# Degree row-sum reduction moved partly to the vector engine, and the final epilogue's per-tile vector work reordered into a software pipeline

A Trainium2 kernel in raw Bass, reviewed for correctness before it was run.

## The reference

~~~python
import numpy as np
import jax
import jax.numpy as jnp
def _softmax(x, axis=-1):
    return jax.nn.softmax(x, axis=axis)
def _gelu(x):
    return jax.nn.gelu(x, approximate=True)
def _silu(x):
    return jax.nn.silu(x)
def _sigmoid(x):
    return jax.nn.sigmoid(x)
def _layernorm(x, axis=-1, eps=1e-05):
    m = jnp.mean(x, axis=axis, keepdims=True)
    v = jnp.var(x, axis=axis, keepdims=True)
    return (x - m) / jnp.sqrt(v + eps)
def _scatter_add(tgt, idx, src, axis=0):
    return tgt.at[idx].add(src)
def _segment_sum(src, seg, n):
    return jax.ops.segment_sum(src, seg, n)
kernel_name = 'mk_adj_resnorm_d2_adj_r2_35a902'
def setup_inputs(seed: int=0):
    np.random.seed(seed)
    _w = jnp.asarray
    def _rec_inputs():
        import jax
        import jax.numpy as jnp
        _gk = jax.random.key(seed)
        x = 7.22e-05 + 1 * jax.random.normal(jax.random.fold_in(_gk, 1), (4096, 256), jnp.float32)
        _w = (1.0 + jnp.arange(4096, dtype=jnp.float32)) ** (-0.5)
        _w = _w / _w.mean()
        _pij = jnp.clip(0.00390625 * _w[:, None] * _w[None, :], 0.0, 1.0)
        _a = jax.random.uniform(jax.random.fold_in(_gk, 2), (4096, 4096)) < _pij
        _a = jnp.logical_or(_a, jnp.eye(4096, dtype=bool))
        _af = _a.astype(jnp.float32)
        _af = _af * jax.random.uniform(jax.random.fold_in(_gk, 3), (4096, 4096), jnp.float32, 0.05, 1)
        adj = _af
        return (x, adj)
    x, adj = _rec_inputs()
    def _L0_gnn_setup():
        import jax, jax.numpy as jnp
        import numpy as np
        N = 8192
        F_IN = 256
        F_OUT = 256
        key = jax.random.key(seed)
        k = jax.random.split(key, 6)
        h = jax.random.normal(k[0], (N, F_IN), dtype=jnp.float32)
        adj = jax.random.uniform(k[1], (N, N), dtype=jnp.float32)
        W_neigh = jax.random.normal(k[2], (F_OUT, F_IN), dtype=jnp.float32) * (1.0 / np.sqrt(F_IN))
        b_neigh = jax.random.normal(k[3], (F_OUT,), dtype=jnp.float32) * 0.01
        W_self = jax.random.normal(k[4], (F_OUT, F_IN), dtype=jnp.float32) * (1.0 / np.sqrt(F_IN))
        b_self = jax.random.normal(k[5], (F_OUT,), dtype=jnp.float32) * 0.01
        return {'h': h, 'adj': adj, 'W_neigh': W_neigh, 'b_neigh': b_neigh, 'W_self': W_self, 'b_self': b_self}
    _L0_gnn_all = _L0_gnn_setup()
    _L0_gnn_in = {k: v for k, v in _L0_gnn_all.items() if k in ('W_neigh', 'b_neigh', 'W_self', 'b_self')}
    del _L0_gnn_all
    def _L1_gnn_setup():
        import jax, jax.numpy as jnp
        import numpy as np
        N = 4096
        DIN = 256
        DOUT = 256
        key = jax.random.key(seed)
        k1, k2, k3 = jax.random.split(key, 3)
        x = jax.random.normal(k1, (N, DIN), dtype=jnp.float32)
        adj = jax.random.uniform(k2, (N, N), dtype=jnp.float32)
        W = jax.random.normal(k3, (DIN, DOUT), dtype=jnp.float32) * (1.0 / np.sqrt(DIN))
        b = jnp.zeros((DOUT,), dtype=jnp.float32)
        return {'x': x, 'adj': adj, 'W': W, 'b': b}
    _L1_gnn_all = _L1_gnn_setup()
    _L1_gnn_in = {k: v for k, v in _L1_gnn_all.items() if k in ('W', 'b')}
    del _L1_gnn_all
    return {'x': x, 'adj': adj, 'L0_gnn_W_neigh': _L0_gnn_in['W_neigh'], 'L0_gnn_b_neigh': _L0_gnn_in['b_neigh'], 'L0_gnn_W_self': _L0_gnn_in['W_self'], 'L0_gnn_b_self': _L0_gnn_in['b_self'], 'L1_gnn_W': _L1_gnn_in['W'], 'L1_gnn_b': _L1_gnn_in['b']}
def reference(x, adj, L0_gnn_W_neigh, L0_gnn_b_neigh, L0_gnn_W_self, L0_gnn_b_self, L1_gnn_W, L1_gnn_b):
    import jax
    import jax.numpy as jnp
    def _L0_gnn_ref(h, adj, W_neigh, b_neigh, W_self, b_self):
        import jax, jax.numpy as jnp
        import numpy as np
        N = 8192
        F_IN = 256
        F_OUT = 256
        deg = jnp.sum(adj, axis=1, keepdims=True) + 1e-05
        adj_norm = adj / deg
        h_neigh = adj_norm @ h
        out = h_neigh @ W_neigh.T + b_neigh + h @ W_self.T + b_self
        return jax.nn.relu(out)
    def _L1_gnn_ref(x, adj, W, b):
        import jax, jax.numpy as jnp
        import numpy as np
        N = 4096
        DIN = 256
        DOUT = 256
        rowsum = adj.sum(axis=1)
        d_inv_sqrt = jnp.where(rowsum > 0, rowsum ** (-0.5), 0.0)
        normalized_adj = d_inv_sqrt[:, None] * adj * d_inv_sqrt[None, :]
        support = normalized_adj @ x
        out = support @ W + b
        return jax.nn.relu(out)
    x = _layernorm(x + _L0_gnn_ref(x, adj, L0_gnn_W_neigh, L0_gnn_b_neigh, L0_gnn_W_self, L0_gnn_b_self), axis=-1)
    x = _layernorm(x + _L1_gnn_ref(x, adj, L1_gnn_W, L1_gnn_b), axis=-1)
    return x
_drawn_inputs = setup_inputs
def setup_inputs(seed=0):
    import zlib
    import numpy as np
    out = dict(_drawn_inputs(seed))
    spreads = {'L1_gnn_b': (0.0, 0.1)}
    factors = {'L0_gnn_b_neigh': 8.0, 'L0_gnn_b_self': 8.0}
    for name, (base, spread) in spreads.items():
        noise = np.random.default_rng([zlib.crc32(name.encode()), seed]).standard_normal(out[name].shape)
        drawn = base * np.exp(spread * noise) if base else spread * noise
        out[name] = jnp.asarray(drawn.astype(out[name].dtype))
    for name, factor in factors.items():
        out[name] = (out[name] * factor).astype(out[name].dtype)
    return out
~~~

## The kernel before

This version passed the check below.

~~~python
import numpy as np
import concourse.bass as bass
from concourse import mybir
from contextlib import ExitStack
N = 4096
F = 256
P = 128
FH = F // P
JT = N // P
IB = 512
NB = N // IB
TB = IB // P
UJ = 2
NU = JT // UJ
UW = UJ * IB
RING = 4
XC = 4
NXC = JT // XC
ZOWN = JT - TB
EPS_DEG = 1e-5
EPS_NORM = 1e-5
TINY = 1e-35
def build(nc, x_nat, xt_in, adj_in, wn_in, bn_in, ws_in, bs_in, w1_in, b1_in, out):
    f32 = mybir.dt.float32
    f32r = mybir.dt.float32r
    ALU = mybir.AluOpType
    ACT = mybir.ActivationFunctionType
    ctx = ExitStack()
    with ctx:
        def sb(name, shape, dt=f32):
            return ctx.enter_context(nc.sbuf_tensor(name, shape, dt))
        def sem(name):
            return ctx.enter_context(nc.semaphore(name))
        x1_dram = nc.dram_tensor("x1_scratch", [NB, TB, P, F], f32, kind="Internal").ap()
        xs = sb("xs", [P, JT, 2, F], f32r)
        zs = sb("zs", [P, ZOWN, 2, F], f32r)
        raw = sb("raw", [P, RING, UW])
        hi = sb("hi", [P, RING, UW], f32r)
        lo = sb("lo", [P, RING, UW], f32r)
        acc = sb("acc", [P, 2, UW])
        st_hi = sb("st_hi", [P, FH, IB], f32r)
        st_lo = sb("st_lo", [P, FH, IB], f32r)
        xt = sb("xt_sb", [P, FH, IB])
        wn = sb("wn_sb", [P, 2, FH, F], f32r)
        ws = sb("ws_sb", [P, 2, FH, F], f32r)
        w1_hi, w1_lo = xs[:, TB], xs[:, TB + 1]
        res = sb("res", [P, TB, F])
        tt = sb("tt", [P, TB, F])
        bias0 = sb("bias0", [P, F])
        bias1 = sb("bias1", [P, F])
        bias_s = sb("bias_s", [P, F])
        ones = sb("ones", [P, 1])
        free_mark = sb("free_mark", [P, 1])
        root_in = sb("root_in", [P, 2 * TB])
        root = sb("root", [P, 2 * TB])
        inv_root = sb("inv_root", [P, 2 * TB])
        newton = sb("newton", [P, 2 * TB])
        rs = root_in[:, TB:2 * TB]
        rstd = inv_root[:, 0:TB]
        pos = sb("pos", [P, TB])
        rdeg = sb("rdeg", [P, TB])
        d_all = sb("d_all", [P, JT])
        d_cur = sb("d_cur", [P, TB])
        stats = sb("stats", [P, TB, 6])
        mv = sb("mv", [P, TB, 2])
        sums = sb("sums", [P, TB])
        nmean = sb("nmean", [P, TB])
        squares = sb("squares", [P, TB])
        nmr = sb("nmr", [P, TB])
        ps_main = [ctx.enter_context(nc.psum_tensor(f"ps_main{i}", [P, FH, IB], f32)) for i in range(2)]
        ps_epi = ctx.enter_context(nc.psum_tensor("ps_epi", [P, TB, 2 * F], f32))
        raw_full = [sem(f"raw_full{s}") for s in range(RING)]
        x_first_full, xh_first, xl_first = sem("x_first_full"), sem("xh_first"), sem("xl_first")
        x_full = [sem(f"x_full{s}") for s in range(2)]
        wn_full, ws_full, w1_full, bias_full = sem("wn_full"), sem("ws_full"), sem("w1_full"), sem("bias_full")
        xt_full, res_full = sem("xt_full"), sem("res_full")
        tt_stored = sem("tt_stored")
        ones_set = sem("ones_set")
        xh_ready, xl_ready = sem("xh_ready"), sem("xl_ready")
        wh_ready, wl_ready = sem("wh_ready"), sem("wl_ready")
        xth_ready, xtl_ready = sem("xth_ready"), sem("xtl_ready")
        h_ready, l_ready, acc_done = sem("h_ready"), sem("l_ready"), sem("acc_done")
        unit_done = sem("unit_done")
        sth_ready, stl_ready = sem("sth_ready"), sem("stl_ready")
        rs_summed, rs_copied = sem("rs_summed"), sem("rs_copied")
        tile_done, tile_read = sem("tile_done"), sem("tile_read")
        root_ready, root_taken = sem("root_ready"), sem("root_taken")
        mean_ready, squares_ready = sem("mean_ready"), sem("squares_ready")
        norm_ready = sem("norm_ready")
        d_ready = sem("d_ready")
        x1_ready, zh_ready, z_ready = sem("x1_ready"), sem("zh_ready"), sem("z_ready")
        half_done, y_ready = sem("half_done"), sem("y_ready")
        dve_chain = sem("dve_chain")
        block = ctx.enter_context(nc.Block())
        def slot(u):
            return u % RING
        def is_last(e):
            return isinstance(e, int) and e == NB - 1
        def is_first(b):
            return isinstance(b, int) and b == 0
        def z_tile(t, e):
            if is_last(e):
                return xs[:, t:t + 1]
            return zs[:, bass.ds(e * TB + t, 1)]
        def moving_weight(layer, part, k):
            if layer == 0:
                return wn[:, part, k, :]
            return (w1_lo if part else w1_hi)[:, k, :]
        def stationary(layer, part, jt, f):
            if layer == 0:
                return xs[:, jt, part, f * P:(f + 1) * P]
            src = zs[:, jt] if jt < ZOWN else xs[:, jt - ZOWN]
            return src[:, part, f * P:(f + 1) * P]
        def layers(eng, one_block, last_epilogue):
            for layer in range(2):
                one_block(layer, 0, 0, None if layer == 0 else (0, NB - 1))
                with eng.Fori(1, NB - 1, 2) as b:
                    one_block(layer, b, 1, (layer, b - 1))
                    one_block(layer, b + 1, 0, (layer, b))
                one_block(layer, NB - 1, 1, (layer, NB - 2))
            last_epilogue((1, NB - 1))
        @block.sync
        def _(sp):
            def load_x(c):
                if c >= 2:
                    sp.wait_ge(xl_ready, c - 1)
                dst = (res, tt)[c % 2]
                sp.dma_start(dst[:, :, :], x_nat[c]).then_inc(x_full[c % 2], 16)
            def load_x_first():
                sp.dma_start(res[:, 0:UJ, :], x_nat[0, :, 0:UJ, :]).then_inc(x_first_full, 16)
            def load_weights():
                sp.dma_start(xt[:, :, 0:F], wn_in).then_inc(wn_full, 16)
                sp.dma_start(xt[:, :, F:2 * F], ws_in).then_inc(ws_full, 16)
                for dst, src in ((bias0, bn_in), (bias_s, bs_in), (bias1, b1_in)):
                    sp.dma_start(dst[:, :], src.rearrange("(a n) -> a n", a=1).to_broadcast([P, F]))\
                      .then_inc(bias_full, 16)
            def load_xt(b, u):
                if u != (6 if is_first(b) else 3):
                    return
                if is_first(b):
                    sp.wait_ge(wl_ready, 2)
                sp.dma_start(xt[:, :, :], xt_in[b]).then_inc(xt_full, 16)
            def load_residual(layer, e):
                if layer == 1:
                    sp.wait_ge(tt_stored, (NB + 1) * 16)
                rows = x_nat[e] if layer == 0 else x1_dram[e].rearrange("t p f -> p t f")
                sp.dma_start(res[:, :, :], rows).then_inc(res_full, 16)
            def one_block(layer, b, parity, epi):
                g0 = b * NU + layer * NB * NU
                for u in range(NU):
                    if epi is None and u == 0:
                        load_x_first()
                    if not (epi is None and u < RING):
                        sp.wait_ge(l_ready, g0 + (u - RING + 1))
                        if layer == 0 or (is_first(b) and u < RING):
                            sp.wait_ge(acc_done, g0 + (u - RING + 1))
                    sp.dma_start(raw[:, slot(u), :], adj_in[b, u]).then_inc(raw_full[slot(u)], 16)
                    if layer == 0:
                        load_xt(b, u)
                    if epi is None:
                        if u == 0:
                            sp.dma_start(res[:, UJ:XC, :], x_nat[0, :, UJ:XC, :]).then_inc(x_full[0], 16)
                        elif u % 2 == 1 and u < NU - 1:
                            load_x((u + 1) // 2)
                        if u == 2:
                            load_weights()
                    elif u == 2:
                        load_residual(*epi)
                        if layer == 1 and is_first(b):
                            sp.dma_start(xt[:, :, 0:F], w1_in).then_inc(w1_full, 16)
            def last_epilogue(epi):
                load_residual(*epi)
                for t in range(TB // 2):
                    sp.wait_ge(y_ready, t + 1)
                    sp.dma_start(out[NB - 1, t], tt[:, t, :]).then_inc(tt_stored, 16)
                sp.wait_ge(tt_stored, (2 * NB + TB) * 16)
            layers(sp, one_block, last_epilogue)
        @block.gpsimd
        def _(pool):
            pool.memset(ones[:, :], 1.0).then_inc(ones_set, 1)
            pool.memset(free_mark[:, :], 0.0).then_inc(tt_stored, 16)
        @block.scalar
        def _(act):
            def split_hi(dst, src):
                return act.activation(dst, src, ACT.Copy)
            def prologue(b, v):
                if v == 9:
                    act.wait_ge(xt_full, (b + 1) * 16)
                    if not is_first(b):
                        act.wait_ge(tile_done, b * TB)
                    split_hi(st_hi[:, :, :], xt[:, :, :]).then_inc(xth_ready, 1)
            def before_unit(n, parity, v):
                if v == 3:
                    act.wait_ge(unit_done, (n + 1) * NU)
                    split_hi(st_hi[:, :, :], ps_main[parity][:, :, :]).then_inc(sth_ready, 1)
            def square_tiles(n, pair):
                act.wait_ge(mean_ready, n * 2 + (pair + 1))
                for t in (2 * pair, 2 * pair + 1):
                    act.activation(ps_epi[:, t, 0:F], tt[:, t, :], ACT.Square, bias=nmean[:, t:t + 1],
                                   accum_out=squares[:, t:t + 1]).then_inc(squares_ready, 1)
            def norm_tile(n, t):
                if t == 0:
                    act.wait_ge(norm_ready, n + 1)
                act.activation(tt[:, t, :], tt[:, t, :], ACT.Identity, bias=nmr[:, t:t + 1],
                               scale=rstd[:, t:t + 1]).then_inc(x1_ready, 1)
            def z_hi(n, e, t):
                act.wait_ge(x1_ready, n * TB + (t + 1))
                act.activation(z_tile(t, e)[:, 0, 0, :], tt[:, t, :], ACT.Copy,
                               scale=d_cur[:, t:t + 1]).then_inc(zh_ready, 1)
            def after_unit(layer, e, v):
                n = e + layer * NB
                if v in (8, 10):
                    square_tiles(n, v // 2 - 4)
                if v == 11:
                    act.wait_ge(root_ready, n + 1)
                    m = 2 * TB if layer == 0 else TB
                    act.activation(root[:, 0:m], root_in[:, 0:m], ACT.Sqrt).then_inc(root_taken, 1)
                if v == 13:
                    norm_tile(n, 0)
                    norm_tile(n, 1)
                    if layer == 0:
                        z_hi(n, e, 0)
                if v == 14:
                    norm_tile(n, 2)
                    norm_tile(n, 3)
                    if layer == 0:
                        z_hi(n, e, 1)
                if v == 15:
                    if layer == 0:
                        z_hi(n, e, 2)
                        z_hi(n, e, 3)
                    act.wait_ge(x1_ready, (n + 1) * TB)
                    dst = (x1_dram if layer == 0 else out)[e]
                    act.dma_start(dst.rearrange("t p f -> p t f"), tt[:, :, :]).then_inc(tt_stored, 16)
            def one_block(layer, b, parity, epi):
                g0 = b * NU + layer * NB * NU
                k0 = b * (NU // RING) + layer * NB * (NU // RING)
                for u in range(NU):
                    if epi is None:
                        if u == 0:
                            act.wait_ge(x_first_full, 16)
                            split_hi(xs[:, 0:UJ, 0, :], res[:, 0:UJ, :]).then_inc(xh_first, 1)
                        elif u == 1 or u % 2 == 0:
                            c = u // 2
                            at = slice(c * XC if c else UJ, (c + 1) * XC)
                            rows = slice(0 if c else UJ, XC)
                            act.wait_ge(x_full[c % 2], 16 * (c // 2 + 1))
                            split_hi(xs[:, at, 0, :], (res, tt)[c % 2][:, rows, :]).then_inc(xh_ready, 1)
                        if u == 5:
                            act.wait_ge(wn_full, 16)
                            split_hi(wn[:, 0], xt[:, :, 0:F]).then_inc(wh_ready, 1)
                            act.wait_ge(ws_full, 16)
                            split_hi(ws[:, 0], xt[:, :, F:2 * F]).then_inc(wh_ready, 1)
                    else:
                        before_unit(epi[1] + epi[0] * NB, 1 - parity, u)
                        if layer == 1 and is_first(b) and u == 6:
                            act.wait_ge(w1_full, 16)
                            split_hi(w1_hi, xt[:, :, 0:F]).then_inc(wh_ready, 1)
                    if layer == 0:
                        prologue(b, u)
                    act.wait_ge(raw_full[slot(u)], (k0 + (u // RING + 1)) * 16)
                    if not (epi is None and u < RING):
                        act.wait_ge(unit_done, g0 + (u - RING + 1))
                    split_hi(hi[:, slot(u), :], raw[:, slot(u), :]).then_inc(h_ready, 1)
                    if epi is not None:
                        after_unit(*epi, u)
            def last_epilogue(epi):
                for f in range(FH):
                    act.wait_ge(half_done, f + 1)
                    split_hi(st_hi[:, f, :], ps_main[1][:, f, :]).then_inc(sth_ready, 1)
                act.wait_ge(root_ready, 2 * NB)
                act.activation(root[:, 0:TB], root_in[:, 0:TB], ACT.Sqrt).then_inc(root_taken, 1)
                act.wait_ge(norm_ready, 2 * NB)
                for t in range(TB // 2, TB):
                    act.activation(tt[:, t, :], tt[:, t, :], ACT.Identity, bias=nmr[:, t:t + 1],
                                   scale=rstd[:, t:t + 1]).then_inc(x1_ready, 1)
                for i, t in enumerate(range(TB // 2, TB)):
                    act.wait_ge(x1_ready, (2 * NB - 1) * TB + i + 1)
                    act.dma_start(out[NB - 1, t], tt[:, t, :]).then_inc(tt_stored, 16)
            layers(act, one_block, last_epilogue)
        LINKS = (4 + 2 * TB + 4, 1 + TB + 4)
        @block.vector
        def _(dve):
            links = [0, 0]
            def link(ins):
                links[0] += 1
                return ins.then_inc(dve_chain, 1)
            def linked():
                dve.wait_ge(dve_chain, links[1] + links[0])
            def split_lo(dst, src, hi_part):
                return dve.tensor_tensor(dst, src, hi_part.bitcast(f32), ALU.subtract)
            def prologue(b, v, p):
                if (v, p) == (9, 1):
                    dve.wait_ge(xth_ready, b + 1)
                    split_lo(st_lo[:, :, :], xt[:, :, :], st_hi[:, :, :]).then_inc(xtl_ready, 1)
            def begin(layer, e):
                links[0], links[1] = 0, e * LINKS[layer] + (NB * LINKS[0] if layer else 0)
            def degrees(e, p):
                if p == 0:
                    dve.wait_ge(rs_summed, e + 1)
                    link(dve.tensor_copy(rs, ps_epi[:, TB - 1, 0:TB]))
                if p == 1:
                    linked()
                    link(dve.tensor_scalar(rdeg[:, :], rs, EPS_DEG, None, ALU.add))
                    dve.tensor_scalar(pos[:, :], rs, 0.0, None, ALU.is_gt).then_inc(rs_copied, 1)
                if p == 2:
                    linked()
                    link(dve.reciprocal(rdeg[:, :], rdeg[:, :]))
                    link(dve.tensor_scalar(rs, rs, TINY, None, ALU.max))
            def scale_product(layer, n, t):
                dve.wait_ge(tile_done, n * TB + (t + 1))
                if t == 0:
                    dve.wait_ge(tt_stored, (n + 1) * 16)
                    linked()
                ins = dve.scalar_tensor_tensor(
                    out=tt[:, t, :], in0=ps_epi[:, t, 0:F], scalar=(rdeg, d_cur)[layer][:, t:t + 1],
                    in1=(bias0, bias1)[layer][:, :], op0=ALU.mult, op1=ALU.add)
                if layer == 0:
                    link(ins)
                else:
                    ins.then_inc(tile_read, 1)
            def add_self(n, t):
                linked()
                dve.tensor_tensor(tt[:, t, :], ps_epi[:, t, F:2 * F], tt[:, t, :], ALU.add)\
                   .then_inc(tile_read, 1)
            def add_residual(n, t):
                if t == 0:
                    dve.wait_ge(res_full, (n + 1) * 16)
                dve.wait_ge(tile_read, n * TB + (t + 1))
                link(dve.scalar_tensor_tensor(out=tt[:, t, :], in0=tt[:, t, :], scalar=0.0, in1=res[:, t, :],
                                              op0=ALU.max, op1=ALU.add, accum_out=sums[:, t:t + 1]))
            def negate_means(pair):
                linked()
                at = slice(2 * pair, 2 * pair + 2)
                dve.tensor_scalar(nmean[:, at], sums[:, at], -1.0 / F, None, ALU.mult).then_inc(mean_ready, 1)
            def root_argument(n):
                dve.wait_ge(squares_ready, (n + 1) * TB)
                dve.tensor_scalar(root_in[:, 0:TB], squares[:, :], 1.0 / F, EPS_NORM, ALU.mult, ALU.add)\
                   .then_inc(root_ready, 1)
            def newton_step(layer, n, step):
                m = 2 * TB if layer == 0 else TB
                r, q, a = inv_root[:, 0:m], newton[:, 0:m], root_in[:, 0:m]
                if step == 0:
                    dve.wait_ge(root_taken, n + 1)
                    link(dve.reciprocal(r, root[:, 0:m]))
                if step == 1:
                    linked()
                    link(dve.scalar_tensor_tensor(out=q, in0=a, scalar=-0.5, in1=r, op0=ALU.mult, op1=ALU.mult))
                if step == 2:
                    linked()
                    link(dve.tensor_tensor(q, q, r, ALU.mult))
                if step == 3:
                    linked()
                    link(dve.scalar_tensor_tensor(out=r, in0=q, scalar=1.5, in1=r, op0=ALU.add, op1=ALU.mult))
            def norm_scales(layer, e):
                linked()
                if layer == 0:
                    r_sum = inv_root[:, TB:2 * TB]
                    dve.tensor_tensor(d_cur[:, :], r_sum, pos[:, :], ALU.mult).then_inc(d_ready, 1)
                    dve.tensor_tensor(d_all[:, bass.ds(e * TB, TB)], r_sum, pos[:, :], ALU.mult)
                dve.tensor_tensor(nmr[:, :], nmean[:, :], rstd, ALU.mult).then_inc(norm_ready, 1)
            def z_lo(n, e, t):
                dve.wait_ge(zh_ready, n * TB + (t + 1))
                z = z_tile(t, e)
                dve.scalar_tensor_tensor(out=z[:, 0, 1, :], in0=tt[:, t, :], scalar=d_cur[:, t:t + 1],
                                         in1=z[:, 0, 0, :].bitcast(f32), op0=ALU.mult,
                                         op1=ALU.subtract).then_inc(z_ready, 1)
            def epilogue(layer, e, parity, v, p):
                n = e + layer * NB
                if (v, p) == (0, 0):
                    begin(layer, e)
                if (v, p) == (3, 0):
                    dve.wait_ge(sth_ready, n + 1)
                    split_lo(st_lo[:, :, :], ps_main[parity][:, :, :], st_hi[:, :, :]).then_inc(stl_ready, 1)
                if v == 4 and layer == 0:
                    degrees(e, p)
                if (v, p) == (4, 0) and layer == 1:
                    link(dve.tensor_copy(d_cur[:, :], d_all[:, bass.ds(e * TB, TB)]))
                if 5 <= v < 5 + TB:
                    if p == 0:
                        scale_product(layer, n, v - 5)
                    if p == 1 and layer == 0:
                        add_self(n, v - 5)
                    if p == 2:
                        add_residual(n, v - 5)
                if v in (7, 9) and p == 1:
                    negate_means((v - 7) // 2)
                if (v, p) == (11, 0):
                    root_argument(n)
                if (v, p) == (11, 2):
                    newton_step(layer, n, 0)
                if v == 12:
                    newton_step(layer, n, p + 1)
                if (v, p) == (13, 0):
                    norm_scales(layer, e)
                if v == 15 and layer == 0:
                    z_lo(n, e, p)
                    if p == 2:
                        z_lo(n, e, 3)
            def one_block(layer, b, parity, epi):
                g0 = b * NU + layer * NB * NU
                def place(u, p):
                    if epi is not None:
                        epilogue(*epi, 1 - parity, u, p)
                    if layer == 0:
                        prologue(b, u, p)
                for u in range(NU):
                    if epi is None:
                        if u == 0:
                            dve.wait_ge(xh_first, 1)
                            split_lo(xs[:, 0:UJ, 1, :], res[:, 0:UJ, :], xs[:, 0:UJ, 0, :]).then_inc(xl_first, 1)
                        elif u == 1 or u % 2 == 0:
                            c = u // 2
                            at = slice(c * XC if c else UJ, (c + 1) * XC)
                            rows = slice(0 if c else UJ, XC)
                            dve.wait_ge(xh_ready, c + 1)
                            split_lo(xs[:, at, 1, :], (res, tt)[c % 2][:, rows, :], xs[:, at, 0, :])\
                                .then_inc(xl_ready, 1)
                        if u == 5:
                            for i, (w, cols) in enumerate(((wn, slice(0, F)), (ws, slice(F, 2 * F)))):
                                dve.wait_ge(wh_ready, i + 1)
                                split_lo(w[:, 1], xt[:, :, cols], w[:, 0]).then_inc(wl_ready, 1)
                        if u == 7:
                            dve.wait_ge(bias_full, 48)
                            dve.tensor_tensor(bias0[:, :], bias0[:, :], bias_s[:, :], ALU.add)
                    elif layer == 1 and is_first(b) and u == 6:
                        dve.wait_ge(wh_ready, 3)
                        split_lo(w1_lo, xt[:, :, 0:F], w1_hi).then_inc(wl_ready, 1)
                    place(u, 0)
                    dve.wait_ge(h_ready, g0 + (u + 1))
                    split_lo(lo[:, slot(u), :], raw[:, slot(u), :], hi[:, slot(u), :]).then_inc(l_ready, 1)
                    place(u, 1)
                    if layer == 0:
                        a = acc[:, parity, :]
                        if u == 0:
                            dve.tensor_copy(a, raw[:, slot(u), :]).then_inc(acc_done, 1)
                        else:
                            dve.wait_ge(acc_done, g0 + u)
                            dve.tensor_tensor(a, a, raw[:, slot(u), :], ALU.add).then_inc(acc_done, 1)
                    place(u, 2)
                assert epi is None or links[0] == LINKS[epi[0]], links
            def last_epilogue(epi):
                layer, e = epi
                n = e + layer * NB
                begin(layer, e)
                link(dve.tensor_copy(d_cur[:, :], d_all[:, e * TB:(e + 1) * TB]))
                for f in range(FH):
                    dve.wait_ge(sth_ready, n + 1 + f)
                    split_lo(st_lo[:, f, :], ps_main[1][:, f, :], st_hi[:, f, :]).then_inc(stl_ready, 1)
                for t in range(TB):
                    scale_product(layer, n, t)
                    add_residual(n, t)
                    linked()
                    link(dve.bn_stats(stats[:, t, :], tt[:, t, :]))
                linked()
                for t in range(TB):
                    last = dve.bn_aggr(mv[:, t, :], stats[:, t, :])
                link(last)
                linked()
                dve.tensor_scalar(root_in[:, 0:TB], mv[:, :, 1], EPS_NORM, None, ALU.add).then_inc(root_ready, 1)
                for step in range(4):
                    newton_step(layer, n, step)
                linked()
                dve.scalar_tensor_tensor(out=nmr[:, :], in0=mv[:, :, 0], scalar=-1.0, in1=rstd,
                                         op0=ALU.mult, op1=ALU.mult).then_inc(norm_ready, 1)
                dve.wait_ge(norm_ready, 2 * NB)
                for t in range(TB // 2):
                    dve.tensor_scalar(tt[:, t, :], tt[:, t, :], rstd[:, t:t + 1], nmr[:, t:t + 1],
                                      ALU.mult, ALU.add).then_inc(y_ready, 1)
            layers(dve, one_block, last_epilogue)
        @block.tensor
        def _(pe):
            def product(ps, rows, weight):
                passes = [(st_hi, 0), (st_hi, 1), (st_lo, 0)]
                for k in range(FH):
                    for q, (st, part) in enumerate(passes):
                        last = pe.matmul(ps, st[:, k, rows], weight(part, k),
                                         start=(k == 0 and q == 0), stop=(k == FH - 1 and q == 2))
                return last
            def prologue(b, u):
                if 9 <= u < 9 + TB:
                    t = u - 9
                    if t == 0:
                        pe.wait_ge(wl_ready, 2)
                        pe.wait_ge(xtl_ready, b + 1)
                    product(ps_epi[:, t, F:2 * F], slice(t * P, (t + 1) * P), lambda part, k: ws[:, part, k, :])
            def epilogue(layer, e, parity, u):
                n = e + layer * NB
                if u == 0 and layer == 0:
                    pe.wait_ge(acc_done, (e + 1) * NU)
                    pe.wait_ge(ones_set, 1)
                    for t in range(TB):
                        for q in range(UJ):
                            at = q * IB + t * P
                            last = pe.matmul(ps_epi[:, TB - 1, t:t + 1], acc[:, parity, at:at + P], ones[:, :],
                                             start=(q == 0), stop=(q == UJ - 1))
                    last.then_inc(rs_summed, 1)
                if 1 <= u < 1 + TB:
                    t = u - 1
                    if t == 0:
                        pe.wait_ge(stl_ready, n + 1)
                    if t == TB - 1 and layer == 0:
                        pe.wait_ge(rs_copied, e + 1)
                    product(ps_epi[:, t, 0:F], slice(t * P, (t + 1) * P),
                            lambda part, k: moving_weight(layer, part, k)).then_inc(tile_done, 1)
            def one_block(layer, b, parity, epi):
                g0 = b * NU + layer * NB * NU
                ps = ps_main[parity]
                for u in range(NU):
                    if epi is None:
                        if u == 0:
                            pe.wait_ge(xl_first, 1)
                        elif u == 1 or u % 2 == 0:
                            pe.wait_ge(xl_ready, u // 2 + 1)
                    if layer == 1 and epi[0] == 0:
                        pe.wait_ge(z_ready, UJ * (u + 1))
                    if layer == 1 and epi[0] == 1 and isinstance(epi[1], int) is False and u == 0:
                        pe.wait_ge(wl_ready, 3)
                    pe.wait_ge(l_ready, g0 + (u + 1))
                    ends = layer == 1 and is_last(b) and u == NU - 1
                    for f, q in [(f, q) for f in range(FH) for q in range(UJ)]:
                        jt = u * UJ + q
                        cols = slice(q * IB, (q + 1) * IB)
                        for i, (part, mov) in enumerate(((0, hi), (0, lo), (1, hi))):
                            last = pe.matmul(ps[:, f, :], stationary(layer, part, jt, f), mov[:, slot(u), cols],
                                             start=(jt == 0 and i == 0), stop=(jt == JT - 1 and i == 2))
                        if ends and q == UJ - 1:
                            last.then_inc(half_done, 1)
                    if not ends:
                        last.then_inc(unit_done, 1)
                    if epi is not None:
                        epilogue(*epi, 1 - parity, u)
                    if layer == 0:
                        prologue(b, u)
            def last_epilogue(epi):
                n = 2 * NB - 1
                for t in range(TB):
                    if t == 0:
                        pe.wait_ge(stl_ready, n + FH)
                    product(ps_epi[:, t, 0:F], slice(t * P, (t + 1) * P),
                            lambda part, k: moving_weight(1, part, k)).then_inc(tile_done, 1)
            layers(pe, one_block, last_epilogue)
def kernel(x, adj, L0_gnn_W_neigh, L0_gnn_b_neigh, L0_gnn_W_self, L0_gnn_b_self, L1_gnn_W, L1_gnn_b):
    import concourse.bacc as bacc
    from concourse.bass_utils import run_bass_kernel_spmd
    as_np = np.asarray
    x, adj = as_np(x), as_np(adj)
    def contraction_rows(w):
        return np.ascontiguousarray(w.reshape(FH, P, F).transpose(1, 0, 2))
    arrays = {
        "x_nat": np.ascontiguousarray(x.reshape(NB, TB, P, F).transpose(0, 2, 1, 3)),
        "xt": np.ascontiguousarray(x.T.reshape(FH, P, NB, IB).transpose(2, 1, 0, 3)),
        "adj_t": np.ascontiguousarray(adj.T.reshape(NU, UJ, P, NB, IB).transpose(3, 0, 2, 1, 4))
                   .reshape(NB, NU, P, UW),
        "wn": contraction_rows(as_np(L0_gnn_W_neigh).T),
        "bn": as_np(L0_gnn_b_neigh),
        "ws": contraction_rows(as_np(L0_gnn_W_self).T),
        "bs": as_np(L0_gnn_b_self),
        "w1": contraction_rows(as_np(L1_gnn_W)),
        "b1": as_np(L1_gnn_b),
    }
    nc = bacc.Bacc("TRN2", target_bir_lowering=False, num_devices=1)
    args = [nc.dram_tensor(name, a.shape, mybir.dt.from_np(a.dtype), kind="ExternalInput").ap()
            for name, a in arrays.items()]
    out = nc.dram_tensor("out", (NB, TB, P, F), mybir.dt.float32, kind="ExternalOutput").ap()
    build(nc, *args, out)
    r = run_bass_kernel_spmd(nc, [arrays], core_ids=[0])
    return r.results[0]["out"].reshape(N, F)
~~~

## The change

The change halves the fp32 row-sum matmuls on the tensor engine. The vector engine first adds the two halves of a block's `acc`, and a new semaphore, `acc_folded`, hands the sum to the tensor engine, which then needs one ones-matmul per tile instead of an accumulating pair. In the tail, scaling, residual addition and `bn_stats` for successive tiles are staggered, so each stage waits on work issued earlier instead of on the instruction just before it. `linked(but=1)` lets the newest chained instruction stay in flight.

~~~diff
--- before.py
+++ after.py
@@ -79,8 +79,9 @@
         xh_ready, xl_ready = sem("xh_ready"), sem("xl_ready")
         wh_ready, wl_ready = sem("wh_ready"), sem("wl_ready")
         xth_ready, xtl_ready = sem("xth_ready"), sem("xtl_ready")
         h_ready, l_ready, acc_done = sem("h_ready"), sem("l_ready"), sem("acc_done")
+        acc_folded = sem("acc_folded")
         unit_done = sem("unit_done")
         sth_ready, stl_ready = sem("sth_ready"), sem("stl_ready")
         rs_summed, rs_copied = sem("rs_summed"), sem("rs_copied")
         tile_done, tile_read = sem("tile_done"), sem("tile_read")
@@ -284,10 +285,10 @@
             links = [0, 0]
             def link(ins):
                 links[0] += 1
                 return ins.then_inc(dve_chain, 1)
-            def linked():
-                dve.wait_ge(dve_chain, links[1] + links[0])
+            def linked(but=0):
+                dve.wait_ge(dve_chain, links[1] + links[0] - but)
             def split_lo(dst, src, hi_part):
                 return dve.tensor_tensor(dst, src, hi_part.bitcast(f32), ALU.subtract)
             def prologue(b, v, p):
                 if (v, p) == (9, 1):
@@ -368,8 +369,12 @@
             def epilogue(layer, e, parity, v, p):
                 n = e + layer * NB
                 if (v, p) == (0, 0):
                     begin(layer, e)
+                if (v, p) == (0, 1) and layer == 0:
+                    dve.wait_ge(acc_done, (e + 1) * NU)
+                    a = acc[:, parity, :]
+                    dve.tensor_tensor(a[:, 0:IB], a[:, 0:IB], a[:, IB:UW], ALU.add).then_inc(acc_folded, 1)
                 if (v, p) == (3, 0):
                     dve.wait_ge(sth_ready, n + 1)
                     split_lo(st_lo[:, :, :], ps_main[parity][:, :, :], st_hi[:, :, :]).then_inc(stl_ready, 1)
                 if v == 4 and layer == 0:
@@ -446,13 +451,16 @@
                 link(dve.tensor_copy(d_cur[:, :], d_all[:, e * TB:(e + 1) * TB]))
                 for f in range(FH):
                     dve.wait_ge(sth_ready, n + 1 + f)
                     split_lo(st_lo[:, f, :], ps_main[1][:, f, :], st_hi[:, f, :]).then_inc(stl_ready, 1)
-                for t in range(TB):
-                    scale_product(layer, n, t)
-                    add_residual(n, t)
-                    linked()
-                    link(dve.bn_stats(stats[:, t, :], tt[:, t, :]))
+                for t in range(TB + 2):
+                    if t < TB:
+                        scale_product(layer, n, t)
+                    if 1 <= t <= TB:
+                        add_residual(n, t - 1)
+                    if t >= 2:
+                        linked(but=1)
+                        link(dve.bn_stats(stats[:, t - 2, :], tt[:, t - 2, :]))
                 linked()
                 for t in range(TB):
                     last = dve.bn_aggr(mv[:, t, :], stats[:, t, :])
                 link(last)
@@ -486,15 +494,13 @@
                     product(ps_epi[:, t, F:2 * F], slice(t * P, (t + 1) * P), lambda part, k: ws[:, part, k, :])
             def epilogue(layer, e, parity, u):
                 n = e + layer * NB
                 if u == 0 and layer == 0:
-                    pe.wait_ge(acc_done, (e + 1) * NU)
+                    pe.wait_ge(acc_folded, e + 1)
                     pe.wait_ge(ones_set, 1)
                     for t in range(TB):
-                        for q in range(UJ):
-                            at = q * IB + t * P
-                            last = pe.matmul(ps_epi[:, TB - 1, t:t + 1], acc[:, parity, at:at + P], ones[:, :],
-                                             start=(q == 0), stop=(q == UJ - 1))
+                        last = pe.matmul(ps_epi[:, TB - 1, t:t + 1], acc[:, parity, t * P:(t + 1) * P],
+                                         ones[:, :], start=True, stop=True)
                     last.then_inc(rs_summed, 1)
                 if 1 <= u < 1 + TB:
                     t = u - 1
                     if t == 0:
~~~

## The check

The check is the build for the chip, then a run in the instruction-level simulator with its race detector on. The run must end, and the outputs must be finite and agree with the reference within bounds. The ways it can end:

A. it passes
B. a data race: two accesses to the same memory (SBUF, PSUM or DRAM) that nothing orders, a PSUM bank conflict among them
C. a semaphore race: a wait that different increments can meet, or an increment or clear that is not ordered with a wait and can change what the wait sees
D. deadlock or hang: instructions wait on each other for ever, whether the build finds the cycle, the simulator stops, or the run times out
E. NaN or inf turns up in an output or on the way
F. wrong values: finite, but they differ from the reference by more than the check allows
G. a read of memory that was never written or still holds another tile's data, or an access out of bounds
H. the build refuses the kernel: no space, an operand or instruction that the hardware rules do not allow, or a check of the builder such as low-precision accumulation
I. the chip stops the program with an error

## The review, before the run

Riskiest first: the counts behind `linked(but=1)`, then the new in-place write to `acc`.

**Chain counts in the last epilogue.** `begin(1, 7)` sets the base to 7·9 + 8·16 = 191. Increments above the base, in issue order, are:
- 1: the `d_cur` copy
- 2: residual 0
- 3: residual 1
- 4: bn 0
- 5: residual 2
- 6: bn 1
- 7: residual 3
- 8: bn 2
- 9: bn 3

The waits before each `bn_stats` are:
- t=2: 3−1 = 2, so residual 0 is done before bn 0.
- t=3: 5−1 = 4, which covers residual 1 (3).
- t=4: 7−1 = 6, which covers residual 2 (5).
- t=5: no residual is issued, so 8−1 = 7, exactly residual 3.

The plain `linked()` that follows waits for 9, so all four `stats` are complete before `bn_aggr`. The drain trip t=5 is the tightest: the value is exact, with no slack.

A wait below the highest outstanding count is sound because only the Vector queue increments `dve_chain`, in order. The passing version already does this on ScalarE: both `norm_tile` calls are issued before `z_hi` waits for the first `x1_ready`.

**Tile hazards in the tail.** `scale_product(t+1)` now precedes `add_residual(t)`.
- Residual t still waits `tile_read >= n * TB + (t + 1)`. Those increments come in tile order from one engine.
- `add_residual(n, 0)` still takes the `res_full` branch, and `scale_product(…, 0)` still waits `tt_stored` 256 and the `d_cur` link.
- The overlapping instructions touch different `tt[:, t]` and `sums[:, t]` slices.
- Each PSUM read still waits for its own `tile_done`, while PE writes only later banks. PE's tail products wait on `stl_ready` alone, so no cycle appears.

**Fold of `acc`.**
- The read after write is closed by `dve.wait_ge(acc_done, (e + 1) * NU)`. The last add of block e made that increment, and the next block's u=0 copy has not been issued yet at (0, 1).
- PE waits `acc_folded >= e + 1`. There is one increment per layer-0 epilogue, eight in all, including e=7, which runs inside layer 1 block 0.
- Parity: `1 - parity` gives 0 for even e and 1 for odd e, also for (0, 7) in layer 1 block 0. It matches the half the block accumulated into.
- Reuse: block e+2 overwrites the half with `tensor_copy` at u=0. Before that, Vector waited `rs_summed >= e + 1` at (4, 0), which follows PE's reads, which follow the fold.

**Deadlock.** PE needs `l_ready` for u=0 and then `acc_folded`. Vector issues the `lo` split first and then the fold, and the fold waits only on Vector's own past work. ScalarE's hi split for u=0 needs `raw_full` for its slot and the `unit_done` of four units back, and SP's load into that slot waits for Vector's work on the same old unit.

**Ordering lost with PE's old `acc_done` wait.** None is lost. `acc_folded` follows the same `acc_done` value, so the earlier `ps_epi` reads and ScalarE Square writes in bank `TB - 1` still precede the row-sum matmuls.

**PSUM flags.** Four `start=True` matmuls write columns 0..3 of one bank. The Trainium skill page "PSUM — Partial Sum Buffer" says a first matmul clears written-bits over the bank and leaves the data. Each group is now a single matmul, so nothing needs those bits later. The self product in columns 256..511 is already complete and is only read.

**Checked and safe.**
- The fold is not linked, so `assert … links[0] == LINKS[…]` still sees 16 and 9.
- `linked()` with `but=0` keeps every other wait's value. Subtracting from a loop expression is already done in `b - 1`.
- Slicing `a[:, 0:IB]` on an access pattern has a precedent in `w1_hi[:, k, :]`.
- There is no new buffer and one new semaphore, about 46 in all.
- Numerics: one fp32 add replaces one PSUM accumulation, so the difference is rounding only.
- `stats` is fully written before `bn_aggr`.

The place that deserves the least trust is the `but=1` arithmetic on the drain trips. It comes out right.

Chances: A 93%, B 2%, C 1%, D 1%, E 0.5%, F 1%, G 0.5%, H 0.7%, I 0.3%.

Forecast: A

## The result

The version passed the check.

## An earlier try

An earlier version of this change failed with a data race:

~~~text
RaceCondition: Single-core race (core 0)
READ(tt) without proper synchronization with prior op WRITE(tt) which is DVE instruction #806, but this READ is only synchronized with DVE instructions through #805.
Prior Instruction I-2969 : DVE TensorScalarPtr wait:S[tile_read]>=63 out=[dt.float32@tt_set+512:[[1024, 128], [1, 256]], dt.float32@sums_set+2:[[4, 128], [1, 1]]] in=[dt.float32@tt_set+512:[[1024, 128], [1, 256]], 0, dt.float32@res_set+512:[[1024, 128], [1, 256]]] op0=AluOpType.max reverse0=False op1=AluOpType.add reverse1=False apply_transpose=False is_tensor_scalar_addr=False is_scalar_tensor_tensor=True is_tensor_tensor_scan=False negate_second_output=False  update:S[dve_chain]++1
Current Instruction I-2975 : DVE BNStats wait:S[dve_chain]>=195 out=[dt.float32@stats_set+12:[[24, 128], [1, 6]]] in=[dt.float32@tt_set+512:[[1024, 128], [1, 256]]]  update:S[dve_chain]++1
~~~

From that version to this one:

~~~diff
--- before.py
+++ after.py
@@ -286,8 +286,8 @@
             def link(ins):
                 links[0] += 1
                 return ins.then_inc(dve_chain, 1)
-            def linked():
-                dve.wait_ge(dve_chain, links[1] + links[0])
+            def linked(but=0):
+                dve.wait_ge(dve_chain, links[1] + links[0] - but)
             def split_lo(dst, src, hi_part):
                 return dve.tensor_tensor(dst, src, hi_part.bitcast(f32), ALU.subtract)
             def prologue(b, v, p):
@@ -458,7 +458,7 @@
                     if 1 <= t <= TB:
                         add_residual(n, t - 1)
                     if t >= 2:
-                        dve.wait_ge(dve_chain, links[1] + t)
+                        linked(but=1)
                         link(dve.bn_stats(stats[:, t - 2, :], tt[:, t - 2, :]))
                 linked()
                 for t in range(TB):
~~~

## Which parts matter

Each of these was run through the same check:

- the change without its part at lines 372 to 372 (from `if (v, p) == (3, 0):`) of the kernel before: deadlocked ("DeadlockException: Deadlock detected! / simulate(): machine quiescent with 7 timeline(s) still parked — deadlock: /   core 0 I-1892: parked on SemWait { wait: SyncWait { sync_type: semaphore, id: 130, ant_name: Some("rs_summed"), wait_mode: sem_ge_reg, wait_value: None, wait_reg: Some("DVE_DVE_layers_fori_1859_i_snap_1862") }, receive_overhead_ns: 7 }")
- the change without its part at lines 490 to 496 (from `pe.wait_ge(acc_done, (e + 1) * NU)`) of the kernel before: failed with a data race ("RaceCondition: Single-core race (core 0) / READ(acc) without proper synchronization with prior op WRITE(acc) which is DVE instruction #47, but this READ is only synchronized with DVE instructions through #46. / Prior Instruction I-1871 : DVE TensorTensor wait:S[acc_done]>=R[DVE_tmp_1864] out=[dt.float32@acc_set:[[2048, 128], [1, 512]]] in=[dt.float32@acc_set:[[2048, 128], [1, 512]], dt.float32@acc_set+512:[[2048, 128], [1, 512]]] op=AluOpType.add  update:S[acc_folded]++1")

## Why

**Chain counts in the tail.** `dve_chain` is incremented only by the Vector queue, in issue order. `begin(1, 7)` makes the base 7·9 + 8·16 = 191. The links above it are: copy 1, residual 0 at 2, residual 1 at 3, bn 0 at 4, residual 2 at 5, bn 1 at 6, residual 3 at 7, bn 2 at 8, bn 3 at 9. `linked(but=1)` waits for 2, 4, 6 and 7 on trips t = 2 to 5. The residuals needed are at 2, 3, 5 and 7. Trips 2 and 5 are exact, and trips 3 and 4 have one to spare.

On trips 2 to 4 the link left open is the residual just issued, for the next tile. On trip 5 no residual is issued, so the open link is bn 2, which writes another `stats` slice. The plain `linked()` afterwards waits for 9, so every `stats` slice is complete before `bn_aggr`.

The earlier try shows the slip. It wrote `dve.wait_ge(dve_chain, links[1] + t)`, which counts the copy and the residuals but not the `bn_stats` links between them. It waits for 193 and 194 on trips 2 and 3, and both suffice. On trip 4 it waits for 195, which is bn 0, while residual 2 is 196.

The tool names exactly that pair. The write to `tt_set+512` waits `tile_read` >= 63 = 60 + 3, so it is residual 2. The read into `stats_set+12`, with `wait:S[dve_chain]>=195`, is bn 2. Trip 5 would have waited for 196 against residual 3 at 198 (not run). The later version changes only this wait, through the new `but` argument, and passes.

The residual's own input is held by `dve.wait_ge(tile_read, n * TB + (t + 1))`, which the regrouping leaves unchanged.

**The fold and its reader.** The fold follows `dve.wait_ge(acc_done, (e + 1) * NU)`, the last add of the block. It writes the first half of `acc` in place, and PE reads that half after `pe.wait_ge(acc_folded, e + 1)`. There are eight folds and eight waits, the last of each during layer 1, block 0.

With the old PE code put back, PE waits on `acc_done`. That count is complete before the fold runs, so nothing orders the fold's write with PE's read. The run reports a race on `acc`, with the fold as the prior write. Those sums would also count the second half twice if PE read after the fold (not run).

With the fold left out, nothing increments `acc_folded`. In code order PE's wait on it stands at u = 0, before `last.then_inc(rs_summed, 1)`. Vector's `dve.wait_ge(rs_summed, e + 1)` stands at (4, 0). PE stops on `acc_folded`, so Vector waits for PE on `rs_summed`. The printed tool line shows the latter wait; PE's is read from the code.

**Reuse of `acc`.** The fold is placed at (0, 1), before the next block's u = 0 `tensor_copy`, which goes to the other parity. Block e + 2 overwrites the folded half only after Vector has passed `rs_summed` >= e + 1.

**PSUM.** Each row-sum column is now one matmul with `start=True, stop=True`. The skill page "PSUM — Partial Sum Buffer" says that such a start clears written-bits and leaves data. No later row-sum matmul needs the bits, and the self product in the same bank is already finished.

**Not settled.** No run isolates the regrouped tail with its old waits, a larger `but`, or the speed of either part.

## On a chip

The pass says nothing about time saved on a chip; no timing is shown. Chain waits of this kind can matter there too: the skill page "VectorE: DVE Perf Modes" reports stale same-engine reads on trn2 when no semaphore stands between consecutive Vector instructions. It also reports that one intervening Vector instruction removed them, and in this tail at least one stands between each residual and its `bn_stats`, so the page does not settle what the earlier try would have read on a chip. That the counts carry over rests on the code.

## The review in hindsight

The forecast was right. The deciding step was listing all nine chain increments in issue order, `bn_stats` included, and comparing each wait with the residual it must cover. The earlier try fails on exactly that count: its 195 reaches bn 0 and stops one short of residual 2. The fold was closed just as soundly. The review tied PE's read to `acc_folded` and counted eight increments, and the two runs with a part left out confirm that both ends are needed.

One small flaw: "The drain trip t=5 is the tightest: the value is exact, with no slack." The review's own numbers show trip 2 equally exact, with a wait for 2 and residual 0 at 2. Its least-trusted place, "the `but=1` arithmetic on the drain trips", was well chosen. The earlier try broke first on trip 4, the first trip on which no `scale_product` is issued.

## What to carry to other kernels

When a loop is regrouped into stages that share one counting semaphore, check that one in-order queue makes all its increments, then write out every increment in issue order and compare each trip's wait with the number of its producer. A formula right on the first trips can fall behind once the consumers increment the same semaphore, as `links[1] + t` did on its third wait. When an in-place step is put between a producer and a reader on another engine, move the reader's wait to the new step's semaphore. The old count is met too early, and a wait without its increment deadlocks.
